# A change to a kernel

A Trainium2 kernel in raw Bass. Each change is traced through the code before it is run; then its result is given, and at the end why.

## The inputs

From the reference program:

~~~python
kernel_name = 'mk_flamingo_gated_d2_seqx_r8_b1e6e2'
~~~

The reference program's inputs, by name, type and shape:

~~~text
x: float32 [4, 256, 256]
ctx_512: float32 [4, 256, 64]
g_xattn: float32 [2]
g_ffn: float32 [2]
L0_xattn_Wq: float32 [64, 64]
L0_xattn_Wk: float32 [64, 64]
L0_xattn_gamma_raw: float32 []
L0_ffn_Wr: float32 [16, 256]
L0_ffn_br: float32 [16]
L0_ffn_W1: float32 [1024, 256]
L0_ffn_W2: float32 [256, 1024]
L1_xattn_Wq: float32 [2048, 256]
L1_xattn_w_kc_q: float32 [16, 128, 192]
L1_xattn_w_kc_kv: float32 [16, 128, 64]
L1_xattn_W_qr: float32 [16, 192, 64]
L1_xattn_W_kr: float32 [16, 64, 64]
L1_xattn_Wo: float32 [256, 2048]
L1_ffn_router_w: float32 [32, 256]
L1_ffn_e_bias: float32 [32]
L1_ffn_W_gate: float32 [32, 256, 128]
L1_ffn_W_up: float32 [32, 256, 128]
L1_ffn_W_down: float32 [32, 128, 256]
L1_ffn_shared_gate: float32 [256, 256]
L1_ffn_shared_up: float32 [256, 256]
L1_ffn_shared_down: float32 [256, 256]
~~~

## The kernel

This version passes the check below. Parts that the changes do not touch are left out, as marked.

~~~python
from contextlib import ExitStack
import concourse.bass as bass
import numpy as np
from concourse import mybir
F32 = mybir.dt.float32
F16 = mybir.dt.float16
ALU = mybir.AluOpType
ACT = mybir.ActivationFunctionType
AX = mybir.AxisListType
P = 128
B, S, D = 4, 256, 256
T = B * S
NT = T // P
KT = D // P
LN_EPS = 1e-5
BIG, NEG = 3.0e38, -3.0e38
DC = 64
TOP_ADJ = int(S * 0.3)
ROUNDS = (TOP_ADJ + 7) // 8
NBLK, BLK, TOP_BLK = 16, 64, 4
# ... lines 21 to 24 left out
CUT = 64
REST = HALF - CUT
QT = 3
E, EI = 32, 128
TOP_E, GROUPS, TOP_G = 4, 8, 3
GE = E // GROUPS
CAP = -(-5 * T // (4 * E))
ROUTE_SCALE = 2.5
EPT = P // CAP
ST_T = -(-E // EPT)
SLOTS = EPT * CAP
# ... lines 36 to 43 left out
        self.std, self.rstd, self.xn = sem(name + "_std"), sem(name + "_rstd"), sem(name + "_xn")
# ... lines 45 to 77 left out
UP = 64.0
UPW = 256.0
# ... lines 80 to 94 left out
        for at, w, cols in ((0, 0, 2 * CUT), (2 * CUT, 1, 2 * REST)):
            pe.transpose(o[:, at:at + cols], g.WQR[u][0:cols, w, :, :].rearrange("q h r -> q (h r)"),
                         g.ident[0:cols, 0:cols])
        mm = pe.transpose(o[:, DQ:DQ + DC], g.WKR[u][:, :, :].rearrange("d h r -> d (h r)"),
                          g.ident[0:DC, 0:DC])
# ... lines 100 to 161 left out
    for part in range(LOADS):
        load_part(sp, g, i, r, u, part)
def stage_first_layer(nc, g, i):
    with ExitStack() as ctx:
        sb = lambda name, shape, dt=F32: ctx.enter_context(nc.sbuf_tensor(name, shape, dt))
        sem = lambda name: ctx.enter_context(nc.semaphore(name))
# ... lines 168 to 173 left out
        SIM, SIG, A, XA = [g.wide[:, u, :].rearrange("p (t s) -> p t s", t=NT) for u in range(4)]
# ... lines 175 to 199 left out
        MK = sb("MK", [P, NT, NBLK], F16)
# ... lines 201 to 231 left out
        with nc.Block() as block:
# ... lines 233 to 263 left out
            def _(pool):
                pool.memset(g.ident[:, :], 0.0).then_inc(id_zero, 1)
                pool.wait_ge(id_zero, 1)
                pool.affine_select(out=g.ident[:, :], in_=g.ident[:, :], compare_op=ALU.not_equal,
                                   fill=1.0, base=0, pattern=[[-1, P]],
                                   channel_multiplier=1).then_inc(id_ok, 1)
# ... lines 270 to 312 left out
            def _(pe):
                def bank(n):
# ... lines 315 to 416 left out
                def result(b, n):
# ... lines 418 to 420 left out
                    for j in range(2):
                        for o in (2 * n, 2 * n + 1):
                            mm = pe.matmul(g.ps[:, YB, D * j:D * j + D], HT[b % 2][:, o, j * P:(j + 1) * P],
                                           W2T[:, o, :], start=(o == 0 and j == 0), stop=(o == HID // P - 1),
                                           skip_group_check=True)
# ... lines 426 to 474 left out
            def _(act):
                def bank(n):
# ... lines 477 to 481 left out
                def projection(h):
                    act.activation(V[:, 512 * h:512 * h + 512], bank(N_V[h])[0:DC, :], ACT.Copy,
                                   scale=1.0 / 16.0).then_inc(emptied, 1)
# ... lines 485 to 509 left out
                for h in range(2):
                    act.activation(g.KH[:, 512 * h:512 * h + 512], bank(N_KV + h), ACT.Copy,
                                   scale=-1.0).then_inc(hi_ok, 1)
                for n in range(3):
                    act.activation(g.shT[:, n, :, :], bank(N_SH + n), ACT.Copy,
                                   scale=UPW if n == 2 else 1.0).then_inc(emptied, 1)
# ... lines 516 to 567 left out
            def _(dve):
                def first(b):
# ... lines 570 to 596 left out
                def second(b):
                    dve.wait_ge(y_ps, b + 1)
                    for j in range(2):
                        t = 2 * b + j
                        dve.scalar_tensor_tensor(out=g.X[:, t, :], in0=g.ps[:, YB, D * j:D * j + D],
                                                 scalar=g.gate[:, 2:3], in1=g.X[:, t, :], op0=ALU.mult,
                                                 op1=ALU.add).then_inc(x2_ok, 1)
                    dve.wait_ge(x2_ok, 2 * b + 2)
                    norm_stats(dve, g, n2, b)
                def rest(b):
# ... lines 607 to 633 left out
                for b in range(B):
                    dve.wait_ge(sim_ok, b + 1)
                    for r in range(ROUNDS):
                        for j in range(2):
                            if r > 0:
                                dve.wait_ge(rep_ok, b * (ROUNDS - 1) * 2 + 2 * (r - 1) + j + 1)
                            src = SIM[:, 2 * b + j, :] if r == 0 else work[:, j, :]
                            dve.max(m8[:, j, r, :], src).then_inc(max_ok, 1)
                        if r < ROUNDS - 1:
                            for j in range(2):
                                dve.wait_ge(max_ok, b * ROUNDS * 2 + 2 * r + j + 1)
                                src = SIM[:, 2 * b + j, :] if r == 0 else work[:, j, :]
# ... lines 646 to 686 left out
def stage_latent_attention(nc, g, i):
    with ExitStack() as ctx:
        sb = lambda name, shape, dt=F32: ctx.enter_context(nc.sbuf_tensor(name, shape, dt))
        sem = lambda name: ctx.enter_context(nc.semaphore(name))
# ... lines 691 to 706 left out
        QA, QP, SC, PTB, CXB, FO = 0, 2, 3, 5, 6, 7
# ... lines 708 to 736 left out
        with nc.Block() as block:
# ... lines 738 to 756 left out
            def _(pe):
# ... lines 758 to 772 left out
                def to_context(q, u, n):
# ... lines 774 to 779 left out
                    for h in range(2):
                        rows = slice(DC * h, DC * h + DC)
# ... lines 782 to 792 left out
                def turn(p, t):
                    pe.wait_ge(norm_ok, 8 * p + (t + 1))
                    pe.wait_ge(t_ok, 8 * p + (t + TOK0))
                    for j in range(4):
                        mm = pe.transpose(g.ps[:, PTB, j * P:(j + 1) * P],
                                          PB[t % 2][:, j // 2, (j % 2) * P:(j % 2 + 1) * P], g.ident[:, :])
                    mm.then_inc(t_ps, 1)
# ... lines 800 to 850 left out
            def _(act):
# ... lines 852 to 867 left out
                def turned(p, t):
                    act.wait_ge(t_ps, 8 * p + (t + 1 + TPS0))
                    act.wait_ge(cx_ps, 4 * p + (t // 2 - 1 + CXPS0))
                    act.activation(PTS[t // 2 % 2][:, :, (t % 2) * P:(t % 2 + 1) * P],
                                   g.ps[:, PTB, :].rearrange("p (j n) -> p j n", j=4),
                                   ACT.Copy).then_inc(t_ok, 1)
                def attended(p, b):
                    act.wait_ge(cx_ps, 4 * p + (b + 1 + CXPS0))
                    act.activation(g.XCH[:, bass.ds(p, 1), S * b:S * b + S], g.ps[:, CXB, 0:S],
                                   ACT.Copy).then_inc(cx_hi, 1)
# ... lines 878 to 904 left out
            def _(pool):
# ... lines 906 to 908 left out
                def summed(q, k):
# ... lines 910 to 912 left out
                    pool.tensor_tensor(RO[:, n, x, :], RO[:, n, x, :], TC[x][:, :], ALU.add).then_inc(sum_ok, 1)
                def normalise(p, t):
                    pool.wait_ge(inv_ok, 8 * p + (t + 1))
                    pool.tensor_tensor(PB[t % 2][:, :, :], PB[t % 2][:, :, :],
                                       inv[:, t % 2, :].unsqueeze(2).broadcast_to([P, 2, S]),
                                       ALU.mult).then_inc(norm_ok, 1)
# ... lines 919 to 930 left out
            def _(dve):
                def rotate(q, k):
# ... lines 933 to 937 left out
                    src = batches(g.ps[:, QA + k % 2, :])
                    dve.tensor_tensor(batches(TS[x][:, :]), src, over(g.sinq), ALU.mult).then_inc(sin_ok, 1)
                    dve.tensor_tensor(batches(TC[x][:, :]), src, over(g.cosq), ALU.mult).then_inc(rope_ok, 1)
# ... lines 941 to 951 left out
                def attended(p, b):
                    dve.wait_ge(cx_hi, 4 * p + (b + 1))
                    cols = slice(S * b, S * b + S)
                    dve.tensor_tensor(g.XCL[:, bass.ds(p, 1), cols], g.ps[:, CXB, 0:S],
                                      g.XCH[:, bass.ds(p, 1), cols], ALU.subtract).then_inc(cx_ok, 1)
                def lowest(p, t):
                    dve.wait_ge(s_ps, 8 * p + (t + 1))
                    dve.tensor_reduce(low[:, t % 2, :], g.ps[:, SC + t % 2, :].rearrange("p (h s) -> p h s", h=2),
                                      AX.X, ALU.min).then_inc(low_ok, 1)
# ... lines 961 to 995 left out
def stage_moe(nc, g, i, out):
    with ExitStack() as ctx:
        sb = lambda name, shape, dt=F32: ctx.enter_context(nc.sbuf_tensor(name, shape, dt))
# ... lines 999 to 1010 stand in the diff
        tp = sb("tp", [P, 4, NT * GROUPS])
        GB = sb("GB", [P, NT, GF + GROUPS])
# ... lines 1013 to 1015 left out
        mz = sb("mz", [P, NT, E])
        MB = sb("MB", [P, NT, EF + E])
        MR = sb("MR", [P, NT, EF + E])
        e8 = sb("e8", [P, NT, 8])
        MK = sb("MKE", [P, NT, E])
        MKb = sb("MKb", [P, NT, E], F16)
        wsel = sb("wsel", [P, NT, E])
        wsum = sb("wsum", [P, 3, NT])
        W = sb("W", [P, NT, E])
# ... lines 1025 to 1066 stand in the diff
        with nc.Block() as block:
# ... lines 1068 to 1084 stand in the diff
                sp.wait_ge(stored, 16 * B)
            @block.gpsimd
# ... lines 1087 to 1103 stand in the diff
                    if t >= 4:
                        pe.wait_ge(g.x_done, NT + t - 3)
                    output_share(pe, g, t, range(PAIRS - 1 if t < 4 else 0, PAIRS)).then_inc(out_ps, 1)
                def turn_normed(q):
                    if q >= 2:
                        pe.wait_ge(xt, q - 1)
                    norm_turn(pe, g, n3, q, g.ps[:, 4 + q % 2, :]).then_inc(xt_ps, 1)
                def shared_rows(n):
                    h, o = shared_steps[n]
                    pe.wait_ge(xt, 2 * h + 2)
                    if n >= 2:
                        pe.wait_ge(hs_ok, n - 1)
                    else:
                        pe.wait_ge(g.x_done, NT + 6 + 2 * n)
                    for w in range(2):
                        for k in range(KT):
                            mm = pe.matmul(g.ps[:, 2 * (n % 2) + w, :], g.shT[:, w, k, o * P:(o + 1) * P],
                                           g.XT[:, k, 512 * h:512 * h + 512], start=(k == 0), stop=(k == KT - 1))
                    mm.then_inc(gu_sh, 1)
# ... lines 1123 to 1126 left out
                def logits(b):
                    pe.wait_ge(xt, b + 1)
                    for t in (2 * b, 2 * b + 1):
                        for k in range(KT):
                            mm = pe.matmul(g.ps[:, 6, t * E:(t + 1) * E], g.XT[:, k, t * P:(t + 1) * P],
                                           g.rwT[:, k, :], start=(k == 0), stop=(k == KT - 1))
# ... lines 1133 to 1141 stand in the diff
                turn_normed(B - 1)
                logits(2)
# ... lines 1144 to 1239 stand in the diff
                        scatter(t, n)
                pe.wait_ge(yl_ok, ST_T)
                for t in range(NT):
                    for n in range(ST_T - 1 if t < 4 else 0, ST_T):
                        mm = scatter(t, n)
                    mm.then_inc(acc_ps, 1)
            @block.scalar
            def _(act):
                def turned_norm(q):
                    act.wait_ge(xt_ps, q + 1)
# ... lines 1250 to 1258 stand in the diff
                        act.wait_ge(hs_ok, n - 1)
                    act.activation(SL[n % 2][:, :], g.ps[:, 2 * (n % 2), :], ACT.Silu).then_inc(sl_ok, 1)
                for q in range(B):
                    norm_root(act, g, n3, q)
# ... lines 1263 to 1266 left out
                act.wait_ge(rl_ps, 1)
                act.activation(SG[:, :, :], g.ps[:, 6, 0:NT * E], ACT.Sigmoid).then_inc(sg_ok, 1)
# ... lines 1269 to 1306 stand in the diff
                def link(ins):
                    nonlocal steps
# ... lines 1309 to 1323 stand in the diff
                                             in1=g.X[:, t, :], op0=ALU.mult, op1=ALU.add).then_inc(g.x_done, 1)
                    if t % 2 == 1:
                        dve.wait_ge(g.x_done, NT + t + 1)
# ... lines 1327 to 1341 stand in the diff
                                       ALU.add))
                four = SBI[:, :, :].rearrange("p t (g a b) -> p (t g) a b", a=2, b=2)
                dve.tensor_tensor(hl[:, 0, :, :], four[:, :, :, 0], four[:, :, :, 1], ALU.max)
                link(dve.tensor_tensor(hl[:, 1, :, :], four[:, :, :, 0], four[:, :, :, 1], ALU.min))
                dve.tensor_tensor(tp[:, 0, :], hl[:, 0, :, 0], hl[:, 0, :, 1], ALU.max)
                dve.tensor_tensor(tp[:, 1, :], hl[:, 0, :, 0], hl[:, 0, :, 1], ALU.min)
                link(dve.tensor_tensor(tp[:, 2, :], hl[:, 1, :, 0], hl[:, 1, :, 1], ALU.max))
                link(dve.tensor_tensor(tp[:, 3, :], tp[:, 1, :], tp[:, 2, :], ALU.max))
                dve.wait_ge(c_fill, 3)
                tg = lambda x: x.rearrange("p (t g) -> p t g", t=NT)
                link(dve.tensor_tensor(GB[:, :, GF:], tg(tp[:, 0, :]), tg(tp[:, 3, :]), ALU.add))
                for t in range(NT):
                    last = dve.max(g8[:, t, :], GB[:, t, :])
# ... lines 1355 to 1369 stand in the diff
                                       gm[:, :, :].unsqueeze(3).broadcast_to([P, NT, GROUPS, GE]), ALU.mult))
                link(dve.tensor_scalar(MB[:, :, EF:], mz[:, :, :], 0.0, None, ALU.add))
                for t in range(NT):
                    last = dve.max(e8[:, t, :], MB[:, t, :])
# ... lines 1374 to 1460 stand in the diff
                        dve.scalar_tensor_tensor(out=g.X[:, t, :], in0=g.ps[:, ACC + b, D * (t % 2):D * (t % 2) + D],
                                                 scalar=fin_gate[:, 0:1], in1=g.X[:, t, :], op0=ALU.mult,
                                                 op1=ALU.add).then_inc(fin_ok, 1)
def store_x(nc, g, out):
    with nc.semaphore("stored") as stored, nc.Block() as block:
        @block.sync
        def _(sp):
            sp.dma_start(out.rearrange("b (t p) d -> p (b t) d", p=P), g.X[:, :, :]).then_inc(stored, 16)
            sp.wait_ge(stored, 16)
def build(nc, i, out, stages=4):
    g = Shared()
    with ExitStack() as ctx:
        sb = lambda name, shape, dt=F32: ctx.enter_context(nc.sbuf_tensor(name, shape, dt))
        sem = lambda name: ctx.enter_context(nc.semaphore(name))
        g.ps = ctx.enter_context(nc.psum_tensor("ps", [P, 8, 512], F32))
        g.X = sb("X", [P, NT, D])
        g.XN = sb("XN", [P, NT, D])
# ... lines 1478 to 1480 left out
        g.ident, g.ident16 = sb("ident", [P, P]), sb("ident16", [P, P], F16)
# ... lines 1482 to 1486 left out
        g.shT = sb("shT", [P, 3, KT, SHARED])
        g.rwT = sb("rwT", [P, KT, E])
        g.d_ropeq = sem("d_ropeq")
        g.x_done = sem("x_done")
        with ExitStack() as middle:
# ... lines 1492 to 1503 left out
            g.d_w = [sem("d_w_even"), sem("d_w_odd")]
# ... lines 1505 to 1515 left out
def rope_tables():
# ... lines 1517 to 1519 left out
        return np.repeat(np.sin(f), 2, axis=-1), np.repeat(np.cos(f), 2, axis=-1)
# ... lines 1521 to 1524 left out
    rows = lambda x: np.ascontiguousarray(x.reshape(2, P, DC).transpose(1, 0, 2))
# ... lines 1526 to 1539 left out
~~~

## The check

Each version is built for the chip and then run in the instruction-level simulator with its race detector on. The run must end, and the outputs must be finite and agree with the reference within bounds. A version can fail by a data race, a semaphore race, a deadlock, NaN or inf, wrong values, a read of memory that it has not written, or a refusal by the build. The simulator fills memory that was never written with NaN and refuses most reads of bytes that still belong to an earlier tile.

## Change 1, to the kernel above

~~~diff
--- before.py
+++ after.py
@@ -999,12 +999,13 @@
         sem = lambda name: ctx.enter_context(nc.semaphore(name))
         RING = 5
         GF, EF = 8 - TOP_G, 8 - TOP_E
-        EP = ST_T * EPT
+        QUART = T // P // 2
+        QCOLS = T // QUART
+        LISTS = CAP // 8
+        ROW = D + E
         eb = sb("eb", [P, E])
-        EG = [sb(f"EG{n}", [P, EPT, KT, EI]) for n in range(RING)]
-        EU = [sb(f"EU{n}", [P, EPT, KT, EI]) for n in range(RING)]
+        EGU = [sb(f"EGU{n}", [P, EPT, KT, 2, EI]) for n in range(RING)]
         ED = [sb(f"ED{n}", [P, EPT, D]) for n in range(RING)]
-        XP = sb("XP", [P, 2, NT, D], F16)
         SG = sb("SG", [P, NT, E])
         SBI = sb("SBI", [P, NT, E])
         hl = sb("hl", [P, 2, NT * GROUPS, 2])
@@ -1025,42 +1026,49 @@
         WR_ = sb("WR_", [P, NT, E])
         out_gate = sb("out_gate", [P, 1])
         fin_gate = sb("fin_gate", [P, 1])
-        WP = sb("WP", [P, NT, 2, EP], F16)
-        place = sb("place", [P, NT, E])
-        ioti = sb("ioti", [P, CAP], mybir.dt.int32)
-        iotf = sb("iotf", [P, CAP])
-        tri = sb("tri", [P, P], F16)
-        ones = sb("ones", [P, P], F16)
-        own = sb("own", [P, EPT])
-        SM = sb("SM", [P, NT, E * CAP], F16)
+        kcoli = sb("kcoli", [P, NT], mybir.dt.int32)
+        kcol = sb("kcol", [P, NT])
+        keys = sb("keys", [P, NT, P], F16)
+        toki = sb("toki", [P, T], mybir.dt.int32)
+        tokf = sb("tokf", [P, T], F16)
+        zero_row = sb("zero_row", [1, ROW])
+        left = sb("left", [P, QCOLS])
+        top = sb("top", [P, CAP])
+        left2 = sb("left2", [E, QUART * CAP])
+        LP = sb("LP", [E, 5 * CAP])
+        PAIRED = E // 2
+        idx = sb("idx", [P, PAIRED], mybir.dt.int32)
+        slot_tok = sb("slot_tok", [P, ST_T])
+        XR = [sb(f"XR{q}", [P, ROW]) for q in range(PAIRED)]
         STT = g.wide[:, :, :].rearrange("p a n -> p (a n)").bitcast(F16)[:, 0:ST_T * T].rearrange(
             "p (n t) -> p n t", n=ST_T)
-        ws = sb("ws", [P, ST_T, 2, EPT])
-        wslot = sb("wslot", [P, ST_T])
-        XG = sb("XG", [P, KT, E * CAP])
+        XG = [sb(f"XG{u}", [P, KT, P]) for u in range(2)]
         SL = [sb(f"SL{u}", [P, 512]) for u in range(2)]
         HS = sb("HS", [P, KT, T])
-        SE = [sb(f"SE{u}", [P, SLOTS]) for u in range(2)]
-        HP = [sb(f"HP{u}", [P, EPT, SLOTS + CAP]) for u in range(2)]
+        SE = [sb(f"SE{u}", [P, EI]) for u in range(2)]
+        HR = [sb(f"HR{u}", [P, EI]) for u in range(2)]
+        HP = sb("HP", [P, 2 * EPT, SLOTS + CAP])
+        rows_dram = nc.dram_tensor("token_rows", [T + 1, ROW], F32).ap()
         YP = sb("YP", [P, ST_T, 2, D], F16)
         count = lambda n: min(EPT, E - EPT * n)
         d_eb, stored, out_ps, gate_ok, xt_ps, xt = map(sem, ["d_eb", "stored", "out_ps", "gate_ok", "xt_ps3", "xt3"])
         n3 = Norm(sem, "n3", 2)
         d_e = [sem(f"d_e{n}") for n in range(RING)]
-        (c_fill, iota_ok, iotf_ok, tri0, tri_ok, own_ok, rl_ps, sg_ok, gu_sh, sl_ok, hs_ok) = map(
-            sem, ["c_fill", "iota_ok", "iotf_ok", "tri0", "tri_ok", "own_ok", "rl_ps",
-                  "sg_ok", "gu_sh", "sl_ok", "hs_ok"])
-        (rt, mk_ok, w_ok, wp_a, wp_b, cnt_ps, place_ok, s_ok, xp_a, xp_b, xg_ps, xg_act, xg_dve, ws_ps,
-         ws_ok) = map(
-            sem, ["rt", "mk_ok2", "w_ok", "wp_a", "wp_b", "cnt_ps", "place_ok", "s_ok", "xp_a", "xp_b",
-                  "xg_ps", "xg_act", "xg_dve", "ws_ps", "ws_ok"])
-        (gu_ps, se_ok, hp_ok, st_ps, st_ok, y_ps, yh_ok, yl_ok, acc_ps, fin_ok, hp0) = map(
-            sem, ["gu_ps", "se_ok", "hp_ok", "st_ps", "st_ok", "y_ps2", "yh_ok", "yl_ok",
+        (c_fill, iota_ok, iotf_ok, keys_ok, zero_ok, rl_ps, sg_ok, gu_sh, sl_ok, hs_ok, d_rows, own_ok) = map(
+            sem, ["c_fill", "iota_ok", "iotf_ok", "keys_ok", "zero_ok", "rl_ps",
+                  "sg_ok", "gu_sh", "sl_ok", "hs_ok", "d_rows", "own_ok"])
+        (rt, mk_ok, w_ok, key_ps, top_ok, list_ps, list_ok, slot_ps, idx_ok, tok_ok, sh_ps, sh_ok) = map(
+            sem, ["rt", "mk_ok2", "w_ok", "key_ps", "top_ok2", "list_ps", "list_ok", "slot_ps", "idx_ok", "tok_ok",
+                  "sh_ps", "sh_ok"])
+        FLIGHT = 4
+        d_g = [sem(f"d_g{q}") for q in range(FLIGHT)]
+        (xt_ps2, xg_ok, gu_ps, se_ok, h_ok, ht_ps, hp_ok, st_ok, y_ps, yh_ok, yl_ok, acc_ps, fin_ok, hp0) = map(
+            sem, ["xt_ps2", "xg_ok", "gu_ps", "se_ok", "h_ok", "ht_ps", "hp_ok", "st_ok", "y_ps2", "yh_ok", "yl_ok",
                   "acc_ps", "fin_ok", "hp0"])
-        chunks = [(0, 11 * CAP), (11 * CAP, 22 * CAP), (22 * CAP, E * CAP)]
-        gathers = [(k, c) for k in range(KT) for c in range(3)]
-        GBANK = [6, 7, 0, 1, 2, 3]
-        GU, Y, STB, ACC, WSB = 0, 2, 6, 4, 5
+        KEYB, LISTB, SLOTB = 6, 0, 1
+        XTB, GU, HTB, Y, SHB, ACC = 0, 2, 4, 6, 4, 0
+        pair_of = lambda n: (EPT * n + count(n) - 1) // 2
+        DOWN_AT = [[n for n in range(ST_T) if pair_of(n) == q - 1] for q in range(PAIRED + 1)]
         TURN_AFTER = (4, 6, 7)
         shared_steps = [(h, o) for h in range(2) for o in range(KT)]
         out_v = out.rearrange("b (t p) d -> p (b t) d", p=P)
@@ -1068,17 +1076,27 @@
             @block.sync
             def _(sp):
                 sp.dma_start(eb[:, :], i["L1_ffn_e_bias"].partition_broadcast(P)).then_inc(d_eb, 16)
-                for n in range(ST_T):
+                def weights(n):
                     c, r = count(n), n % RING
-                    if n >= RING:
-                        sp.wait_ge(y_ps, n - RING + 1)
                     es = slice(EPT * n, EPT * n + c)
-                    sp.dma_start(EG[r][:, 0:c], i["L1_ffn_W_gate"][es].rearrange("e (k p) n -> p e k n", p=P)
-                                 ).then_inc(d_e[r], 16)
-                    sp.dma_start(EU[r][:, 0:c], i["L1_ffn_W_up"][es].rearrange("e (k p) n -> p e k n", p=P)
-                                 ).then_inc(d_e[r], 16)
+                    for w, name in enumerate(("L1_ffn_W_gate", "L1_ffn_W_up")):
+                        sp.dma_start(EGU[r][:, 0:c, :, w, :], i[name][es].rearrange("e (k p) n -> p e k n", p=P)
+                                     ).then_inc(d_e[r], 16)
                     sp.dma_start(ED[r][:, 0:c], i["L1_ffn_W_down"][es].rearrange("e p n -> p e n")
                                  ).then_inc(d_e[r], 16)
+                for n in range(RING):
+                    weights(n)
+                rows_v = rows_dram[0:T, :].rearrange("(t p) d -> p t d", p=P)
+                sp.wait_ge(zero_ok, 1)
+                sp.dma_start(rows_dram[T:T + 1, :], zero_row[:, :]).then_inc(d_rows, 16)
+                for q in range(B):
+                    sp.wait_ge(n3.xn, 2 * q + 2)
+                    sp.dma_start(rows_v[:, 2 * q:2 * q + 2, 0:D], g.XN[:, 2 * q:2 * q + 2, :]).then_inc(d_rows, 16)
+                sp.wait_ge(w_ok, 1)
+                sp.dma_start(rows_v[:, :, D:ROW], W[:, :, :]).then_inc(d_rows, 16)
+                for n in range(RING, ST_T):
+                    sp.wait_ge(y_ps, n - RING + 1)
+                    weights(n)
                 for b in range(B):
                     sp.wait_ge(fin_ok, 2 * b + 2)
                     sp.dma_start(out_v[:, 2 * b:2 * b + 2, :], g.X[:, 2 * b:2 * b + 2, :]).then_inc(stored, 16)
@@ -1087,17 +1105,25 @@
             def _(pool):
                 pool.memset(GB[:, :, 0:GF], BIG).then_inc(c_fill, 1)
                 pool.memset(MB[:, :, 0:EF], BIG).then_inc(c_fill, 1)
-                pool.memset(WP[:, :, :, E:EP], 0.0).then_inc(c_fill, 1)
-                pool.iota(ioti[:, :], [[1, CAP]], base=1, channel_multiplier=0).then_inc(iota_ok, 1)
-                pool.memset(ones[:, :], 1.0).then_inc(tri0, 1)
-                pool.memset(tri[:, :], 1.0).then_inc(tri0, 1)
-                pool.wait_ge(iota_ok, 1)
-                pool.tensor_copy(iotf[:, :], ioti[:, :]).then_inc(iotf_ok, 1)
-                pool.wait_ge(tri0, 2)
-                pool.affine_select(out=tri[:, :], in_=tri[:, :], compare_op=ALU.is_gt, fill=0.0, base=0,
-                                   pattern=[[1, P]], channel_multiplier=-1).then_inc(tri_ok, 1)
-                for u in range(2):
-                    pool.memset(HP[u][:, :, :], 0.0).then_inc(hp0, 1)
+                pool.memset(LP[:, :], 0.0).then_inc(c_fill, 1)
+                pool.memset(zero_row[:, :], 0.0).then_inc(zero_ok, 1)
+                pool.iota(kcoli[:, :], [[-P, NT]], base=T, channel_multiplier=-1).then_inc(iota_ok, 1)
+                pool.iota(toki[:, :], [[1, T]], base=0, channel_multiplier=0).then_inc(iota_ok, 1)
+                pool.wait_ge(iota_ok, 2)
+                pool.tensor_copy(kcol[:, :], kcoli[:, :]).then_inc(iotf_ok, 1)
+                pool.wait_ge(iotf_ok, 1)
+                pool.tensor_tensor(keys[:, :, :], g.ident16[:, :].unsqueeze(1).broadcast_to([P, NT, P]),
+                                   kcol[:, :].unsqueeze(2).broadcast_to([P, NT, P]), ALU.mult).then_inc(keys_ok, 1)
+                pool.tensor_copy(tokf[:, :], toki[:, :]).then_inc(iotf_ok, 1)
+                pool.memset(HP[:, :, :], 0.0).then_inc(hp0, 1)
+                pool.wait_ge(d_rows, 16 * (B + 2))
+                pool.wait_ge(idx_ok, 1)
+                for q in range(PAIRED):
+                    if q >= FLIGHT:
+                        pool.wait_ge(d_g[q % FLIGHT], 16 * (q // FLIGHT))
+                    pool.indirect_dma_start(XR[q][:, :], None, rows_dram[:, :],
+                                            bass.IndirectOffsetOnAxis(ap=idx[:, q:q + 1], axis=0)
+                                            ).then_inc(d_g[q % FLIGHT], 16)
             @block.tensor
             def _(pe):
                 def output(t):
@@ -1133,9 +1159,11 @@
                     return mm
                 def shared_down(t):
                     for k in range(KT):
-                        pe.matmul(acc(t), HS[:, k, t * P:(t + 1) * P], g.shT[:, 2, k, :],
-                                  start=(t % 2 == 0 and k == 0), stop=False, skip_group_check=True)
-                acc = lambda t: g.ps[:, ACC + t // 2, D * (t % 2):D * (t % 2) + D]
+                        mm = pe.matmul(half_bank(SHB, t), HS[:, k, t * P:(t + 1) * P], g.shT[:, 2, k, :],
+                                       start=(k == 0), stop=(k == KT - 1))
+                    if t % 2 == 1:
+                        mm.then_inc(sh_ps, 1)
+                half_bank = lambda first, t: g.ps[:, first + t // 2, D * (t % 2):D * (t % 2) + D]
                 shared_rows(0)
                 logits(0)
                 logits(1)
@@ -1144,96 +1172,102 @@
                 logits(3).then_inc(rl_ps, 1)
                 for n in range(1, 4):
                     shared_rows(n)
-                pe.wait_ge(mk_ok, 2)
-                pe.wait_ge(tri_ok, 1)
+                pe.wait_ge(mk_ok, 1)
+                pe.wait_ge(keys_ok, 1)
                 for t in range(NT):
-                    for m in range(t + 1):
-                        mm = pe.matmul(g.ps[:, 5, t * E:(t + 1) * E], (tri if m == t else ones)[:, :],
-                                       MKb[:, m, :], start=(m == 0), stop=(m == t))
-                mm.then_inc(cnt_ps, 1)
-                pe.wait_ge(place_ok, 1)
-                for t in range(2):
+                    quarter, j = t // 2, t % 2
+                    mm = pe.matmul(g.ps[E * quarter:E * quarter + E, KEYB, j * P:(j + 1) * P], MKb[:, t, :],
+                                   keys[:, t, :], start=True, stop=True)
+                mm.then_inc(key_ps, 1)
+                pe.wait_ge(hs_ok, 2)
+                for t in range(4):
                     shared_down(t)
-                def slot_weights(t):
-                    for n in range(ST_T):
-                        m = CAP * count(n)
-                        mm = pe.matmul(g.ps[0:m, WSB, 2 * EPT * n:2 * EPT * (n + 1)],
-                                       SM[:, t, SLOTS * n:SLOTS * n + m], WP[:, t, :, EPT * n:EPT * n + EPT],
-                                       start=(t == 0 and n == 0), stop=(t == NT - 1), skip_group_check=True)
-                    return mm
+                pe.wait_ge(hs_ok, 3)
+                pe.wait_ge(top_ok, 2 * LISTS - 1)
+                for a in range(QUART):
+                    mm = pe.matmul(g.ps[0:E, LISTB, a * CAP:(a + 1) * CAP], g.ident[:, E * a:E * a + E], top[:, :],
+                                   start=True, stop=True)
+                mm.then_inc(list_ps, 1)
+                pe.wait_ge(list_ok, 2 * LISTS - 1)
+                pe.wait_ge(c_fill, 3)
+                for h in range(2):
+                    pe.matmul(g.ps[DC * h:DC * h + DC, SLOTB, 0:PAIRED], LP[:, 2 * CAP:2 * CAP + DC],
+                              g.ident[0:E, h:h + E:2], start=True, stop=True)
+                for j in range(EPT):
+                    mm = pe.matmul(g.ps[0:SLOTS, SLOTB, PAIRED:PAIRED + ST_T],
+                                   LP[:, (2 - j) * CAP:(2 - j) * CAP + SLOTS],
+                                   g.ident[0:E, j:j + EPT * ST_T:EPT], start=(j == 0), stop=(j == EPT - 1))
+                mm.then_inc(slot_ps, 1)
                 pe.wait_ge(hs_ok, 4)
-                pe.wait_ge(xp_b, B)
-                for t in range(NT):
-                    pe.wait_ge(s_ok, t + 1)
-                    for (k, c), bank in zip(gathers, GBANK):
-                        a, z = chunks[c]
-                        for part in range(2):
-                            mm = pe.matmul(g.ps[:, bank, 0:z - a], XP[:, part, t, k * P:(k + 1) * P],
-                                           SM[:, t, a:z], start=(t == 0 and part == 0),
-                                           stop=(t == NT - 1 and part == 1))
-                    if t == NT - 1:
-                        mm.then_inc(xg_ps, 1)
-                    if t == 4:
-                        pe.wait_ge(wp_b, 1)
-                        pe.wait_ge(c_fill, 3)
-                    if t >= 4:
-                        slot_weights(2 * (t - 4))
-                        mm = slot_weights(2 * (t - 4) + 1)
-                mm.then_inc(ws_ps, 1)
-                def gate_up(n):
-                    r = n % RING
-                    pe.wait_ge(d_e[r], 48 * (n // RING + 1))
-                    if n >= 2:
-                        pe.wait_ge(hp_ok, n - 1)
-                    for j in range(count(n)):
-                        xs = slice((EPT * n + j) * CAP, (EPT * n + j + 1) * CAP)
-                        for w, wt in enumerate((EG[r], EU[r])):
-                            for k in range(KT):
-                                mm = pe.matmul(g.ps[:, GU + n % 2, w * SLOTS + j * CAP:w * SLOTS + (j + 1) * CAP],
-                                               wt[:, j, k, :], XG[:, k, xs], start=(k == 0), stop=(k == KT - 1))
+                for t in range(4, NT):
+                    shared_down(t)
+                def turn_rows(q):
+                    pe.wait_ge(d_g[q % FLIGHT], 16 * (q // FLIGHT + 1))
+                    if q >= 2:
+                        pe.wait_ge(xg_ok, q - 1)
+                    if q == 1:
+                        pe.wait_ge(tok_ok, 1)
+                    for k in range(KT):
+                        mm = pe.transpose(g.ps[:, XTB + q % 2, k * P:(k + 1) * P], XR[q][:, k * P:(k + 1) * P],
+                                          g.ident[:, :])
+                    mm.then_inc(xt_ps2, 1)
+                def gate_up(q):
+                    pe.wait_ge(xg_ok, q + 1)
+                    if q >= 2:
+                        pe.wait_ge(h_ok, q - 1)
+                    for e in (2 * q, 2 * q + 1):
+                        pe.wait_ge(d_e[e // EPT % RING], 48 * (e // EPT // RING + 1))
+                    for k in range(KT):
+                        for h in range(2):
+                            e = 2 * q + h
+                            mm = pe.matmul(g.ps[DC * h:DC * h + DC, GU + q % 2, 0:2 * EI],
+                                           XG[q % 2][:, k, DC * h:DC * h + DC],
+                                           EGU[e // EPT % RING][:, e % EPT, k, :, :].rearrange("p w n -> p (w n)"),
+                                           start=(k == 0), stop=(k == KT - 1))
                     mm.then_inc(gu_ps, 1)
-                def turn(n):
-                    m = CAP * count(n)
-                    if n >= 2:
-                        pe.wait_ge(st_ok, n - 1)
-                    o = g.ps[0:m, STB + n % 2, :].bitcast(F16)
-                    for t in range(NT):
-                        mm = pe.transpose(o[:, t * P:(t + 1) * P], SM[:, t, SLOTS * n:SLOTS * n + m],
-                                          g.ident16[:, :])
-                    mm.then_inc(st_ps, 1)
+                def turn_hidden(q):
+                    pe.wait_ge(h_ok, q + 1)
+                    if q >= 2:
+                        pe.wait_ge(hp_ok, q - 1)
+                    else:
+                        pe.wait_ge(sh_ok, q + 1)
+                    pe.transpose(g.ps[:, HTB + q % 2, 0:P], HR[q % 2][:, :], g.ident[:, :]).then_inc(ht_ps, 1)
                 def down(n):
                     m = CAP * count(n)
-                    pe.wait_ge(hp_ok, n + 1)
+                    pe.wait_ge(hp_ok, pair_of(n) + 1)
                     if n >= 2:
                         pe.wait_ge(yl_ok, n - 1)
-                    flat = HP[n % 2][:, :, :].rearrange("p j w -> p (j w)")
+                    else:
+                        pe.wait_ge(sh_ok, n + 3)
+                    flat = HP[:, :, :].rearrange("p j w -> p (j w)")
                     for j in range(count(n)):
-                        mm = pe.matmul(g.ps[0:m, Y + n % 2, 0:D], flat[:, SLOTS * j:SLOTS * j + m],
+                        at = EPT * (n % 2) * (SLOTS + CAP) + SLOTS * j
+                        mm = pe.matmul(g.ps[0:m, Y + n % 2, 0:D], flat[:, at:at + m],
                                        ED[n % RING][:, j, :], start=(j == 0), stop=(j == count(n) - 1))
                     mm.then_inc(y_ps, 1)
-                pe.wait_ge(xg_act, 1)
-                turn(0)
-                pe.wait_ge(xg_dve, 1)
-                turn(1)
-                pe.wait_ge(xg_act, 3)
-                pe.wait_ge(xg_dve, 3)
-                for n in range(ST_T):
-                    gate_up(n)
-                    if n + 2 < ST_T:
-                        turn(n + 2)
-                    if n >= 1:
-                        down(n - 1)
-                pe.wait_ge(st_ok, ST_T)
-                pe.wait_ge(ws_ok, 1)
-                for t in range(2, NT):
-                    shared_down(t)
-                down(ST_T - 1)
+                turn_rows(0)
+                turn_rows(1)
+                gate_up(0)
+                for q in range(PAIRED):
+                    if q + 2 < PAIRED:
+                        turn_rows(q + 2)
+                    if q + 1 < PAIRED:
+                        gate_up(q + 1)
+                    turn_hidden(q)
+                    for n in DOWN_AT[q]:
+                        down(n)
+                for n in DOWN_AT[PAIRED]:
+                    down(n)
+                acc = lambda t: half_bank(ACC, t)
                 def scatter(t, n):
                     m = CAP * count(n)
                     for part in range(2):
-                        mm = pe.matmul(acc(t), STT[0:m, n, t * P:(t + 1) * P], YP[0:m, n, part, :], start=False,
+                        mm = pe.matmul(acc(t), STT[0:m, n, t * P:(t + 1) * P], YP[0:m, n, part, :],
+                                       start=(t % 2 == 0 and n == 0 and part == 0),
                                        stop=(n == ST_T - 1 and part == 1), skip_group_check=True)
                     return mm
+                pe.wait_ge(st_ok, ST_T)
+                pe.wait_ge(h_ok, PAIRED)
                 pe.wait_ge(yl_ok, ST_T - 1)
                 for t in range(4):
                     for n in range(ST_T - 1):
@@ -1250,9 +1284,6 @@
                     act.activation(g.XT[:, :, S * q:S * q + S],
                                    g.ps[:, 4 + q % 2, :].rearrange("p (k s) -> p k s", k=KT),
                                    ACT.Copy).then_inc(xt, 1)
-                    act.wait_ge(n3.xn, 2 * q + 2)
-                    act.activation(XP[:, 0, 2 * q:2 * q + 2, :], g.XN[:, 2 * q:2 * q + 2, :], ACT.Copy,
-                                   scale=UP).then_inc(xp_a, 1)
                 def shared_gate(n):
                     act.wait_ge(gu_sh, n + 1)
                     if n >= 2:
@@ -1269,38 +1300,33 @@
                 shared_gate(1)
                 shared_gate(2)
                 shared_gate(3)
-                act.wait_ge(w_ok, 1)
-                act.activation(WP[:, :, 0, 0:E], W[:, :, :], ACT.Copy, scale=UPW).then_inc(wp_a, 1)
-                act.wait_ge(xg_ps, 1)
-                for n, ((k, c), bank) in enumerate(zip(gathers, GBANK)):
-                    if n % 2 == 0:
-                        a, z = chunks[c]
-                        act.activation(XG[:, k, a:z], g.ps[:, bank, 0:z - a], ACT.Copy,
-                                       scale=1.0 / UP).then_inc(xg_act, 1)
+                def rows_turned(q):
+                    act.wait_ge(xt_ps2, q + 1)
+                    if q >= 2:
+                        act.wait_ge(gu_ps, q - 1)
+                    act.activation(XG[q % 2][:, :, :], g.ps[:, XTB + q % 2, 0:D].rearrange("p (k s) -> p k s", k=KT),
+                                   ACT.Copy).then_inc(xg_ok, 1)
+                def gated(q):
+                    act.wait_ge(gu_ps, q + 1)
+                    if q >= 2:
+                        act.wait_ge(h_ok, q - 1)
+                    act.activation(SE[q % 2][:, :], g.ps[:, GU + q % 2, 0:EI], ACT.Silu).then_inc(se_ok, 1)
                 def results(n):
                     m = CAP * count(n)
                     act.wait_ge(y_ps, n + 1)
-                    if n == 0:
-                        act.wait_ge(ws_ok, 1)
-                    act.activation(YP[0:m, n, 0, :], g.ps[0:m, Y + n % 2, 0:D], ACT.Copy,
-                                   scale=wslot[0:m, n:n + 1]).then_inc(yh_ok, 1)
-                def turned(n):
-                    m = CAP * count(n)
-                    act.wait_ge(st_ps, n + 1)
-                    act.wait_ge(st_ok, n)
-                    act.activation(STT[0:m, n, :], g.ps[0:m, STB, :].bitcast(F16), ACT.Copy).then_inc(st_ok, 1)
-                turned(0)
-                for n in range(ST_T):
-                    m = CAP * count(n)
-                    act.wait_ge(gu_ps, n + 1)
-                    if n >= 2:
-                        act.wait_ge(hp_ok, n - 1)
-                    act.activation(SE[n % 2][:, 0:m], g.ps[:, GU + n % 2, 0:m], ACT.Silu).then_inc(se_ok, 1)
-                    if n >= 1:
-                        results(n - 1)
-                    if n % 2 == 0 and n + 2 < ST_T:
-                        turned(n + 2)
-                results(ST_T - 1)
+                    act.activation(YP[0:m, n, 0, :], g.ps[0:m, Y + n % 2, 0:D], ACT.Copy).then_inc(yh_ok, 1)
+                rows_turned(0)
+                rows_turned(1)
+                for q in range(PAIRED):
+                    gated(q)
+                    if q + 2 < PAIRED:
+                        rows_turned(q + 2)
+                    if q >= 1:
+                        for n in DOWN_AT[q - 1]:
+                            results(n)
+                for q in (PAIRED - 1, PAIRED):
+                    for n in DOWN_AT[q]:
+                        results(n)
             @block.vector
             def _(dve):
                 steps = 0
@@ -1309,15 +1335,8 @@
                     steps += 1
                     ins.then_inc(rt, 1)
                     dve.wait_ge(rt, steps)
-                id3 = g.ident[:, 0:SLOTS].rearrange("p (j c) -> p j c", j=EPT)
-                dve.tensor_reduce(own[:, :], id3, AX.X, ALU.add).then_inc(own_ok, 1)
                 link(dve.tensor_scalar(fin_gate[:, :], g.gate[:, 3:4], 1.0 / UPW, None, ALU.mult))
                 link(dve.tensor_scalar(out_gate[:, :], g.gate[:, 1:2], 1.0 / UP, None, ALU.mult))
-                def second_part(q):
-                    t = slice(2 * q, 2 * q + 2)
-                    dve.wait_ge(xp_a, q + 1)
-                    dve.scalar_tensor_tensor(out=XP[:, 1, t, :], in0=g.XN[:, t, :], scalar=UP, in1=XP[:, 0, t, :],
-                                             op0=ALU.mult, op1=ALU.subtract).then_inc(xp_b, 1)
                 for t in range(NT):
                     dve.wait_ge(out_ps, t + 1)
                     dve.scalar_tensor_tensor(out=g.X[:, t, :], in0=g.ps[:, OUT_BANKS[t % 4], 0:D], scalar=out_gate[:, 0:1],
@@ -1327,15 +1346,12 @@
                         norm_stats(dve, g, n3, t // 2)
                         norm_inverse(dve, g, n3, t // 2)
                         norm_apply(dve, g, n3, t // 2)
-                    elif t >= 4:
-                        second_part(t // 2 - 2)
                 def shared(n):
                     h, o = shared_steps[n]
                     dve.wait_ge(sl_ok, n + 1)
                     dve.tensor_tensor(HS[:, o, 512 * h:512 * h + 512], SL[n % 2][:, :],
                                       g.ps[:, 2 * (n % 2) + 1, :], ALU.mult).then_inc(hs_ok, 1)
                 shared(0)
-                second_part(B - 2)
                 dve.wait_ge(d_eb, 16)
                 dve.wait_ge(sg_ok, 1)
                 link(dve.tensor_tensor(SBI[:, :, :], SG[:, :, :], eb[:, :].unsqueeze(1).broadcast_to([P, NT, E]),
@@ -1355,15 +1371,14 @@
                     if t < NT - 1:
                         last.then_inc(own_ok, 1)
                 link(last)
-                dve.wait_ge(own_ok, NT)
+                dve.wait_ge(own_ok, NT - 1)
                 for t in range(NT):
                     last = dve.match_replace(GR[:, t, :], g8[:, t, :], GB[:, t, :], NEG)
                     if t < NT - 1:
                         last.then_inc(own_ok, 1)
                 link(last)
-                dve.wait_ge(own_ok, 2 * NT - 1)
+                dve.wait_ge(own_ok, 2 * NT - 2)
                 link(dve.tensor_tensor(gm[:, :, :], GB[:, :, GF:], GR[:, :, GF:], ALU.not_equal))
-                second_part(B - 1)
                 shared(1)
                 sp4 = lambda x: x.rearrange("p t (g a) -> p t g a", a=GE)
                 link(dve.tensor_tensor(sp4(mz[:, :, :]), sp4(SBI[:, :, :]),
@@ -1374,87 +1389,98 @@
                     if t < NT - 1:
                         last.then_inc(own_ok, 1)
                 link(last)
-                dve.wait_ge(own_ok, 3 * NT - 2)
+                dve.wait_ge(own_ok, 3 * NT - 3)
                 for t in range(NT):
                     last = dve.match_replace(MR[:, t, :], e8[:, t, :], MB[:, t, :], NEG)
                     if t < NT - 1:
                         last.then_inc(own_ok, 1)
                 link(last)
-                dve.wait_ge(own_ok, 4 * NT - 3)
+                dve.wait_ge(own_ok, 4 * NT - 4)
                 dve.tensor_tensor(MKb[:, :, :], MB[:, :, EF:], MR[:, :, EF:], ALU.not_equal).then_inc(mk_ok, 1)
                 dve.tensor_tensor(MK[:, :, :], MB[:, :, EF:], MR[:, :, EF:], ALU.not_equal).then_inc(mk_ok, 1)
+                shared(2)
+                dve.wait_ge(key_ps, 1)
+                def longest(out, first, rest, done):
+                    n = 0
+                    for r in range(LISTS):
+                        src = first if r == 0 else rest
+                        dve.max(out[:, 8 * r:8 * r + 8], src).then_inc(done, 1)
+                        n += 1
+                        if r < LISTS - 1:
+                            dve.wait_ge(done, n)
+                            dve.match_replace(rest, out[:, 8 * r:8 * r + 8], src, 0.0).then_inc(done, 1)
+                            n += 1
+                            dve.wait_ge(done, n)
+                longest(top[:, :], g.ps[:, KEYB, 0:QCOLS], left[:, :], top_ok)
                 dve.wait_ge(mk_ok, 2)
-                shared(2)
-                dve.wait_ge(cnt_ps, 1)
-                dve.scalar_tensor_tensor(out=place[:, :, :],
-                                         in0=g.ps[:, 5, 0:NT * E].rearrange("p (t e) -> p t e", t=NT),
-                                         scalar=1.0, in1=MK[:, :, :], op0=ALU.add,
-                                         op1=ALU.mult).then_inc(place_ok, 1)
-                dve.wait_ge(place_ok, 1)
-                dve.wait_ge(iotf_ok, 1)
-                def one_hot(t):
-                    dve.tensor_tensor(SM[:, t, :].rearrange("p (e c) -> p e c", c=CAP),
-                                      place[:, t, :].unsqueeze(2).broadcast_to([P, E, CAP]),
-                                      iotf[:, :].unsqueeze(1).broadcast_to([P, E, CAP]),
-                                      ALU.is_equal).then_inc(s_ok, 1)
-                one_hot(0)
-                shared(3)
-                for t in range(1, 4):
-                    one_hot(t)
                 link(dve.tensor_tensor(wsel[:, :, :], SG[:, :, :], MK[:, :, :], ALU.mult))
                 link(dve.tensor_reduce(wsum[:, 0, :], wsel[:, :, :], AX.X, ALU.add))
                 link(dve.tensor_scalar(wsum[:, 1, :], wsum[:, 0, :], 1e-20, None, ALU.add))
                 link(dve.reciprocal(wsum[:, 2, :], wsum[:, 1, :]))
                 link(dve.tensor_tensor(WR_[:, :, :], wsel[:, :, :],
                                        wsum[:, 2, :].unsqueeze(2).broadcast_to([P, NT, E]), ALU.mult))
-                dve.tensor_scalar(W[:, :, :], WR_[:, :, :], ROUTE_SCALE, None, ALU.mult).then_inc(w_ok, 1)
-                one_hot(4)
-                dve.wait_ge(w_ok, 1)
-                dve.wait_ge(wp_a, 1)
-                dve.scalar_tensor_tensor(out=WP[:, :, 1, 0:E], in0=W[:, :, :], scalar=UPW, in1=WP[:, :, 0, 0:E],
-                                         op0=ALU.mult, op1=ALU.subtract).then_inc(wp_b, 1)
-                for t in range(5, NT):
-                    one_hot(t)
-                dve.wait_ge(xg_ps, 1)
-                for n, ((k, c), bank) in enumerate(zip(gathers, GBANK)):
-                    if n % 2 == 1:
-                        a, z = chunks[c]
-                        dve.tensor_scalar(XG[:, k, a:z], g.ps[:, bank, 0:z - a], 1.0 / UP, None,
-                                          ALU.mult).then_inc(xg_dve, 1)
-                dve.wait_ge(ws_ps, 1)
-                link(dve.tensor_tensor(ws[0:SLOTS].rearrange("p n a j -> p (n a) j"),
-                                       g.ps[0:SLOTS, WSB, 0:2 * EPT * ST_T].rearrange("p (n j) -> p n j", j=EPT),
-                                       own[0:SLOTS, :].unsqueeze(1).broadcast_to([SLOTS, 2 * ST_T, EPT]), ALU.mult))
-                dve.tensor_reduce(wslot[0:SLOTS, :], ws[0:SLOTS].rearrange("p n a j -> p n (a j)"), AX.X,
-                                  ALU.add).then_inc(ws_ok, 1)
+                dve.tensor_scalar(W[:, :, :], WR_[:, :, :], ROUTE_SCALE * UPW, None, ALU.mult).then_inc(w_ok, 1)
+                dve.wait_ge(list_ps, 1)
+                dve.wait_ge(c_fill, 3)
+                longest(LP[:, 2 * CAP:3 * CAP], g.ps[0:E, LISTB, 0:QUART * CAP], left2[:, :], list_ok)
+                shared(3)
+                dve.wait_ge(slot_ps, 1)
+                dve.tensor_scalar(idx[:, :], g.ps[:, SLOTB, 0:PAIRED], -1.0, float(T), ALU.mult,
+                                  ALU.add).then_inc(idx_ok, 1)
+                dve.tensor_scalar(slot_tok[0:SLOTS, :], g.ps[0:SLOTS, SLOTB, PAIRED:PAIRED + ST_T], -1.0, float(T),
+                                  ALU.mult, ALU.add).then_inc(tok_ok, 1)
+                for b in range(B):
+                    dve.wait_ge(sh_ps, b + 1)
+                    dve.scalar_tensor_tensor(out=g.X[:, 2 * b:2 * b + 2, :],
+                                             in0=g.ps[:, SHB + b, :].rearrange("p (t d) -> p t d", t=2),
+                                             scalar=fin_gate[:, 0:1], in1=g.X[:, 2 * b:2 * b + 2, :], op0=ALU.mult,
+                                             op1=ALU.add).then_inc(sh_ok, 1)
+                dve.wait_ge(tok_ok, 1)
+                dve.wait_ge(iotf_ok, 2)
+                def placed(n):
+                    m = CAP * count(n)
+                    dve.tensor_scalar(STT[0:m, n, :], tokf[0:m, :], slot_tok[0:m, n:n + 1], None,
+                                      ALU.is_equal).then_inc(st_ok, 1)
+                def hidden(q):
+                    dve.wait_ge(d_g[q % FLIGHT], 16 * (q // FLIGHT + 1))
+                    dve.wait_ge(se_ok, q + 1)
+                    if q >= 2:
+                        dve.wait_ge(ht_ps, q - 1)
+                    for h in range(2):
+                        rows = slice(DC * h, DC * h + DC)
+                        ins = dve.scalar_tensor_tensor(out=HR[q % 2][rows, :], in0=SE[q % 2][rows, :],
+                                                       scalar=XR[q][rows, D + 2 * q + h:D + 2 * q + h + 1],
+                                                       in1=g.ps[rows, GU + q % 2, EI:2 * EI], op0=ALU.mult,
+                                                       op1=ALU.mult)
+                    ins.then_inc(h_ok, 1)
+                def hidden_turned(q):
+                    e = 2 * q
+                    dve.wait_ge(ht_ps, q + 1)
+                    used = (e + 1) // EPT - 1
+                    if used >= 1:
+                        dve.wait_ge(y_ps, used)
+                    at = e % (2 * EPT)
+                    dve.tensor_copy(HP[:, at:at + 2, 0:CAP],
+                                    g.ps[:, HTB + q % 2, 0:P].rearrange("p (h s) -> p h s", h=2)[:, :, 0:CAP]
+                                    ).then_inc(hp_ok, 1)
                 def second(n):
                     m = CAP * count(n)
                     dve.wait_ge(yh_ok, n + 1)
-                    dve.scalar_tensor_tensor(out=YP[0:m, n, 1, :], in0=g.ps[0:m, Y + n % 2, 0:D],
-                                             scalar=wslot[0:m, n:n + 1], in1=YP[0:m, n, 0, :], op0=ALU.mult,
-                                             op1=ALU.subtract).then_inc(yl_ok, 1)
-                def turned(n):
-                    m = CAP * count(n)
-                    dve.wait_ge(st_ps, n + 1)
-                    dve.wait_ge(st_ok, n)
-                    dve.tensor_copy(STT[0:m, n, :], g.ps[0:m, STB + 1, :].bitcast(F16)).then_inc(st_ok, 1)
-                turned(1)
-                dve.wait_ge(hp0, 2)
-                for n in range(ST_T):
-                    m = CAP * count(n)
-                    dve.wait_ge(se_ok, n + 1)
-                    if n >= 2:
-                        dve.wait_ge(y_ps, n - 1)
-                    c = count(n)
-                    dve.tensor_tensor(HP[n % 2][:, 0:c, 0:CAP],
-                                      SE[n % 2][:, 0:m].rearrange("p (j w) -> p j w", j=c),
-                                      g.ps[:, GU + n % 2, SLOTS:SLOTS + m].rearrange("p (j w) -> p j w", j=c),
-                                      ALU.mult).then_inc(hp_ok, 1)
-                    if n >= 1:
-                        second(n - 1)
-                    if n % 2 == 1 and n + 2 < ST_T:
-                        turned(n + 2)
-                second(ST_T - 1)
+                    dve.tensor_tensor(YP[0:m, n, 1, :], g.ps[0:m, Y + n % 2, 0:D], YP[0:m, n, 0, :],
+                                      ALU.subtract).then_inc(yl_ok, 1)
+                dve.wait_ge(hp0, 1)
+                for q in range(PAIRED):
+                    hidden(q)
+                    if q >= 1:
+                        hidden_turned(q - 1)
+                        for n in DOWN_AT[q - 1]:
+                            second(n)
+                    if q < ST_T:
+                        placed(q)
+                hidden_turned(PAIRED - 1)
+                for q in (PAIRED - 1, PAIRED):
+                    for n in DOWN_AT[q]:
+                        second(n)
                 for b in range(B):
                     dve.wait_ge(acc_ps, 2 * b + 2)
                     for t in (2 * b, 2 * b + 1):
~~~

### Trace

1. Inventory. Constants: CAP=40, EPT=3, ST_T=11, SLOTS=120, LISTS=5, QUART=4, QCOLS=256, PAIRED=16, ROW=288.
   - Buffers: XP, SM, WP, place, tri, ones and wslot go. keys, tokf, top, LP, idx, XR, HR and rows_dram come. EG and EU become EGU.
   - sp: token rows and W are written to DRAM between weights 0..4 and 5..10.
   - pool: fills, iotas, keys, then 16 gathers on four d_g semaphores.
   - PE: key matmuls (bank 6), lists (0), slots (1), shared_down (4..7), pairs (0/1, 2/3, 4/5), down (6/7), scatter (0..3).
   - act, dve: matching evacuations, `longest`, new own_ok counts.

2. own_ok. The `own` reduce and its increment are gone. Each of the four eight-trip loops adds 7, giving 7, 14, 21, 28. The waits NT-1, 2NT-2, 3NT-3 and 4NT-4 are those numbers.

3. Keys. kcol is 1024-128t-p, from 1024 down to 1. These are integers below 2048, exact in fp16. Tile t writes partitions 32(t//2).. and columns 128(t%2).., so all 128 partitions and 256 columns of bank 6 are written before `longest` reads them. The old contents of bank 6, the logits, were read by the Sigmoid, which precedes sg_ok, the routing and mk_ok. `pe.wait_ge(mk_ok, 1)` needs only MKb, the first of two increments from one FIFO engine. The j=1 `start=True` clears bits, not the finished data of j=0.

4. `longest`: five max and four match_replace make 9 increments, with dve waits at 1..8. PE waits for 2*5-1=9. Are duplicate zeros harmful? Replacing 0 by 0 changes nothing, and nonzero keys are unique. `left` is wholly written by the first replace before it is read. The result keeps the 40 earliest tokens per expert, in token order.

5. Lists and slots. Bank 0 last held gate rows n=2 and bank 1 its up rows; `pe.wait_ge(hs_ok, 3)` closes both. Identity columns 32a..32a+31 pick quarter a. LP has 200 columns: data in 80..119, zeros elsewhere through c_fill 3. The pair matmul reads 80..143, putting slot s of expert 2q+h at partition 64h+s. The tile matmul reads from 80, 40 and 0, so j data lands at 40j..40j+39. For j=2, n=10 it reads identity column 32 on rows 0..31, which is zero. Strided slices have 16 and 11 elements, matching the outputs. Empty slots give idx=1024, the zero row inside T+1 rows.

6. DRAM rows. Six DMAs feed d_rows: zero, four XN, W. Pool waits for 16*6=96, the full total, so partial completions cannot satisfy it. XN writes columns 0..255 and W writes 256..287, disjoint. sp waits for n3.xn 2q+2 and w_ok. The engine rule that queue order does not order a DMA's read after an earlier DMA's write is met by this wait.

7. Gathers. q=4 waits for d_g[0]>=16 before it adds to it, so the 16-count cannot be filled by two DMAs in flight, the hazard the Trainium skill describes in DMA: Bandwidth & Descriptors. XR has 16 separate buffers. `idx_ok` orders the index reads.

8. Shared output. shared_down(0..3) needs the first half of HS: hs_ok 2. Banks 4/5 held the turned norm, and shared_rows(2) already waited for xt 4. Banks 6/7: bank 6 is free by top_ok 9. shared_down(4..7) waits for hs_ok 4. dve adds bank 4+b after sh_ps b+1. Does the final read of g.X follow that write with only an acc_ps wait? PE waits for sh_ok 1, 2 in turn_hidden and 3, 4 in down(0), down(1), all before the scatter, so acc_ps carries it.

9. Pair banks. turn_rows(0) writes bank 0 after d_g[0], which follows idx_ok and so the list reads. turn_rows(1) adds tok_ok for bank 1. gate_up(0), (1) take banks 2/3 after hs_ok 4; later trips wait for h_ok q-1. XG reuse waits for gu_ps q-1, HR reuse for ht_ps q-1, SE reuse for h_ok q-1.

10. gate_up interleaves h=0 and h=1 groups in one bank. Does the second start clear the first group? The PSUM page of the Trainium skill limits the clear to the quadrants written: h=0 covers partitions 0..63, h=1 64..127. The groups do not meet. Whether the group check follows quadrants is not printed; the addresses are disjoint.

11. HP. Expert e sits at block e%6, width 160. For j, the window starts at 120j, so data at 160j falls at column 40j; other columns hit positions 40..159, zeroed by the memset behind hp0. Reuse: q=3 (e=6) waits for y_ps (7//3)-1=1, down(0), which read blocks 0..2, and the pair writes 0,1. q=4 writes blocks 2,3 and waits for y_ps 2. q=15 waits for 9, and down(8) is issued at PE trip 14.

12. Schedule. pair_of gives 1,2,4,5,7,8,10,11,13,14,15, so downs run at trips 2,3,5,6,8,9,11,12,14,15,16. PE trip 2: down(0) needs hp_ok 2, from hidden_turned(1) in dve trip 2, which needs ht_ps 2 from PE trip 1. dve second(0) in trip 3 needs results(0) in act trip 3, after rows_turned(5), which needs PE's turn_rows(5) at the start of trip 3; no cycle. down(2) at trip 5 needs yl_ok 1, already given. Trips 15 and 16 are drained by the tail loops on act and dve.

13. Weights. d_e gains 48 per tile; tile 10 waits for 144. EGU refill waits for y_ps n-4, and down(n-5) follows all gates of that tile by hp_ok. ED arrives under the same 48. The moved refills sit behind w_ok, which depends on no later weights.

14. Scale. W carries 2.5*256 and multiplies hidden rows through column D+2q+h; fin_gate divides by 256, as with the shared path. The down projection is linear, so applying the weight earlier is valid.

15. Scatter. STT compares exact fp16 token ids with fp32 slot_tok; eleven `placed` calls reach st_ok 11. Banks 0..3 are free by h_ok 16 and xg_ok 16. Only even t with n=0 starts; odd t finds clear bits and overwrites. The final loop reads ACC+b = b.

16. Space and legality. SM, XP and the large XG free about 38 KiB; XR, toki, tokf and keys add about 26 KiB. Pool touches no PSUM, and no dve instruction has two PSUM tensors.

17. Weighing. No fault was met. The riskiest new access is the gather from rows_dram into XR, closed by `pool.wait_ge(d_rows, 16 * (B + 2))` with `idx_ok`. The remaining doubt is a check on the interleaved groups or the slot matmuls. The forecast is a pass.

Verdict before the run: it passes the check (chance of passing: 80 in 100).

### Result

The version passed the check. It also gave the right result on a Trainium2 chip.

## Why change 1 passed

A near version failed with a data race:

~~~text
PsumBankConflict: PSUM bank conflict (core 0): PE WRITE(ps) and the earlier DVE READ(ps) both use PSUM bank 1, partitions 0-31, and nothing orders them: the earlier instruction is DVE instruction #718 and engine PE is only synchronized with DVE instructions through #717.
Prior Instruction I-5402 : DVE TensorScalarPtr out=[dt.float32@slot_tok_set:[[11, 120], [1, 11]]] in=[dt.float32@ps_set+528:[[4096, 120], [1, 11]], -1, 1024] op0=AluOpType.mult reverse0=False op1=AluOpType.add reverse1=False apply_transpose=False is_tensor_scalar_addr=False is_scalar_tensor_tensor=False is_tensor_tensor_scan=False negate_second_output=False  update:S[tok_ok]++1
[cut]
~~~

From that version to this one:

~~~diff
--- before.py
+++ after.py
@@ -1206,4 +1206,6 @@
                     if q >= 2:
                         pe.wait_ge(xg_ok, q - 1)
+                    if q == 1:
+                        pe.wait_ge(tok_ok, 1)
                     for k in range(KT):
                         mm = pe.transpose(g.ps[:, XTB + q % 2, k * P:(k + 1) * P], XR[q][:, k * P:(k + 1) * P],
~~~

The delicate place is PSUM bank 1. It holds the slot results until dve has read them twice: for `idx`, which fires `idx_ok`, and then for `slot_tok`, which fires `tok_ok`. Of these two, Pool waits only for `idx_ok` before the gathers; its other wait, `d_rows`, does not follow the `slot_tok` read. A PE that waits only for `d_g[1]` is therefore ordered after the first read alone, yet `turn_rows(1)` writes its transposes to `XTB + q % 2`, bank 1. `turn_rows(0)` uses bank 0, whose list reads precede `idx_ok` in dve order.

The near version lacks exactly `if q == 1: pe.wait_ge(tok_ok, 1)`. Its message names a PE write in bank 1 against DVE #718, the `slot_tok` TensorScalarPtr carrying `S[tok_ok]++1`, with PE synchronized only through #717, likely the `idx` instruction. The two also overlap in columns: the read covers columns 16 to 26, which lie inside columns 0 to 127 of the first transpose (the two transposes together write columns 0 to 255). The message goes by bank and partitions, which agrees with the PSUM page's rule to guard by bank and quadrant. With the wait, the write follows the read. Later writes to bank 1 come after it on PE, whose matmuls complete in order by the TensorE page.

The trace in hindsight. The forecast was right. Step 9 decided it: "turn_rows(1) adds tok_ok for bank 1" is the line whose absence fails. Step 17 ranked the gather from `rows_dram` as riskiest; the near run shows a break at bank 1, while the gather's waits hold as step 6 and step 7 counted (6 DMAs, 96; 16 before reuse). Recounted: 9 increments in `longest`, downs at trips 2, 3, 5, 6, 8, 9, 11, 12, 14, 15, 16, 144 on `d_e`. The pass settles the doubt of steps 10 and 17 on interleaved groups in one bank; the right chip result agrees with the disjoint quadrants. Step 3's routing order leans partly on left-out lines.

To carry over. When a PSUM bank is reused after several reads, check that the new writer waits for the last read of that bank; a DMA chained to an earlier read does not order it, even if the columns differ.
